# A change to a kernel

A Trainium2 kernel in raw Bass. Each change is traced through the code before it is run; then its result is given, and at the end why.

## The inputs

From the reference program:

~~~python
kernel_name = 'mk_decoder_preln_d1_seqx_r4_5aa9d0'
~~~

The reference program's inputs, by name, type and shape:

~~~text
x: float32 [8, 100, 256]
ctx_1024: float32 [8, 361, 256]
L0_attn_Wq: float32 [256, 256]
L0_attn_bq: float32 [256]
L0_attn_Wk: float32 [256, 256]
L0_attn_bk: float32 [256]
L0_attn_Wv: float32 [256, 256]
L0_attn_bv: float32 [256]
L0_attn_Wo: float32 [256, 256]
L0_attn_bo: float32 [256]
L0_attn_token_positions: int32 [512]
L0_xattn_W: float32 [256, 256]
L0_xattn_b: float32 [256]
L0_ffn_Wg: float32 [256, 8]
L0_ffn_W1: float32 [8, 256, 512]
L0_ffn_W2: float32 [8, 512, 256]
~~~

## The kernel

This version passes the check below. Parts that the changes do not touch are left out, as marked.

~~~python
import concourse.bass as bass
from concourse import mybir
from concourse.alu_op_type import AluOpType as ALU
from contextlib import ExitStack
B, S, D = 8, 100, 256
ROW = D + 2
H, DK = 16, 16
M = 361
E, F = 8, 512
KC = D // 128
FC = F // 128
MC = [128, 128, M - 256]
CAP = B * S // E
EPS = 1e-5
QKW = 2 * D
STACK = 64 + 3 * DK
VW = DK + 1
ROUNDS = (CAP + 7) // 8
SLOT = 128
NT = (B * S + E * (SLOT - 1)) // SLOT
NL = (B * S + SLOT - 1) // SLOT
R16 = 0
RA, RB = 64, 72
RSP = 80
RTOT, RLOW = 144, 208
RCW = 272
def decoder_layer(nc, x, ctx_t, ctx_n, wqkv_t, wo_t, biases, rope, w_x, b_x, wg, w1, w2,
                  ident, causal, router_const, tie_order, before, steps, out):
    fp32, bf16, fp16 = mybir.dt.float32, mybir.dt.bfloat16, mybir.dt.float16
    ACT = mybir.ActivationFunctionType
    AX = mybir.AxisListType
    stack = ExitStack()
    with stack:
        def sb(name, shape, dt=fp32):
            return stack.enter_context(nc.sbuf_tensor(name, shape, dt))
        def pb(name, shape):
            return stack.enter_context(nc.psum_tensor(name, shape, fp32))
        def sem(name):
            return stack.enter_context(nc.semaphore(name))
# ... lines 40 to 53 left out
        idf = sb("idf", [128, 128])
# ... lines 55 to 59 left out
        idb = sb("idb", [S, 128], bf16)
        idh = sb("idh", [S, S], fp16)
        causb = sb("causb", [S, 4 * S], bf16)
        rb = sb("rb", [S, QKW])
# ... lines 64 to 77 left out
        zT = sb("zT", [128, KC, S])
        t1 = sb("t1", [S, QKW])
        t2 = sb("t2", [S, QKW])
        qk = sb("qk", [S, QKW])
        st = sb("st", [S, 2, H, 4, DK], fp16)
        sTq = sb("sTq", [128, H // 2, 128], fp16)
        sTk = sb("sTk", [128, H // 2, S], fp16)
        v = sb("v", [S, D])
        vh = sb("vh", [S, H, VW], fp16)
        vl = sb("vl", [S, H, VW], fp16)
        smax = sb("smax", [S, 4, 4])
        big = sb("big", [S, 2 * H * S])
        sm = big[:, 0:H * S].rearrange("p (i h s) -> p i h s", i=4, h=4)
        pr = big[:, H * S:].rearrange("p (h s) -> p h s", h=H)
        rb2 = big[:, 0:QKW]
        caus = big[:, H * S:H * S + 4 * S]
        ph = sb("ph", [S, 2, 4, 128], fp16)
        pl = sb("pl", [S, 2, 4, 128], fp16)
# ... lines 96 to 157 left out
        def pair(width, dt=fp32):
            words = width * (1 if dt is fp32 else 2) // (1 if dt is fp32 else 4)
            tiles = []
            for _ in range(2):
                at = taken[0]
                taken[0] += words
                tiles.append(old_ctx[:, at:at + words] if dt is fp32 else old_ctx[:, at:at + words].bitcast(dt))
            return tiles
# ... lines 166 to 171 left out
        x_sorted = nc.dram_tensor("x_sorted", (NT * SLOT, D), fp32)[:]
        r_sorted = nc.dram_tensor("r_sorted", (NT * SLOT, ROW), fp32)[:]
        out_rows = out.rearrange("b s d -> (b s) d")
        scores = pb("scores", [128, 4, 512])
        bank = [scores[:, i, :] for i in range(4)] + [pb(f"bank{i}", [128, 512])[:] for i in range(4, 8)]
# ... lines 177 to 185 left out
        z_ready, zT_made, zT_kept = sem("z_ready"), sem("zT_made"), sem("zT_kept")
        qk_made, v_made, v_kept = sem("qk_made"), sem("v_made"), sem("v_kept")
        rope_step, rope_made, qk_ready = sem("rope_step"), sem("rope_made"), sem("qk_ready")
        xb_ready = sem("xb_ready")
        hi_ready, lo_ready = sem("hi_ready"), sem("lo_ready")
        qkT_made, qkT_kept = sem("qkT_made"), sem("qkT_kept")
        v_step, v_ready = sem("v_step"), sem("v_ready")
        s_made, smax_made, sm_made, p_ready = sem("s_made"), sem("smax_made"), sem("sm_made"), sem("p_ready")
        pT_made, ph_kept, pT_kept, av_made = (sem(n) for n in ("pT_made", "ph_kept", "pT_kept", "av_made"))
        rec_made, o_ready = sem("rec_made"), sem("o_ready")
        oT_made, oT_kept = sem("oT_made"), sem("oT_kept")
# ... lines 197 to 220 left out
        def pipeline(eng, last_lag, body):
            def at(i):
                return lambda lag: (i - lag) if 0 <= i - lag < B else None
            for i in range(last_lag + 1):
                body(at(i))
            with eng.Fori(last_lag + 1, B) as i:
                body(lambda lag: i - lag if lag else i)
            for i in range(B, B + last_lag):
                body(at(i))
        def tile_pipeline(eng, step, three_experts=lambda t: [None] * 3):
            def peeled(i, first_tile, e):
                a, b, c = [i - lag if 0 <= i - lag < NT else None for lag in range(3)]
                step(a, b, c, i % 2, [None if t is None else e[t - first_tile] for t in (b, c)])
# ... lines 234 to 243 left out
        def every_second(eng, s, tile, k, past=0):
            n = (16 * (tile // 2 + 1 - past)) if isinstance(tile, int) else (tile - k) * 8 + 16 * (1 - past)
            at_least(eng, s[k], n)
        def at_least(eng, s, value, most=None):
            if isinstance(value, int):
                if most is not None:
                    value = min(value, most)
                if value <= 0:
                    return
            eng.wait_ge(s, value)
        def inverse_deviation(pool, k, b, done):
            pool.wait_ge(mv_made[k], b + 1)
            nc.gpsimd.tensor_add(veps[k][:], mv[k][:, 1:2], eps[:]).then_inc(veps_made[k], 1)
            pool.wait_ge(veps_made[k], b + 1)
            at_least(pool, done, b)
            nc.gpsimd.tensor_tensor(rstd[k][:], veps[k][:], mhalf[:], ALU.pow).then_inc(rstd_made[k], 1)
        def first(b):
            return isinstance(b, int) and b == 0
        def pT_bank(g):
            return bank[5 - g % 2][0:S, 0:4 * S].rearrange("p (h s) -> p h s", h=4)
        def qkT_bank(k):
            return bank[5 - k].bitcast(fp16)[:, 0:H // 2 * S].rearrange("p (j s) -> p j s", j=H // 2)
        def head(n):
            return 2 * (n % (H // 2)) + n // (H // 2)
# ... lines 268 to 285 left out
            def weights(e):
                at_least(sp, w_low, 2 * e)
                sp.dma_start(w1_in[:], w1[:, bass.ds(e * KC, KC), :]).then_inc(w_in[0], 16)
                sp.dma_start(w2_in[:], w2[:, bass.ds(e * FC, FC), :]).then_inc(w_in[1], 16)
# ... lines 290 to 301 left out
            def load_x(t, k):
                at_least(sp, xT_made, t - 1)
                sp.dma_start(xg[k], x_sorted[bass.ds(t * SLOT, SLOT), :]).then_inc(xg_loaded[k], 16)
            def load_r(t, k):
                at_least(sp, out_ready, t - 1)
                sp.dma_start(rg[k], r_sorted[bass.ds(t * SLOT, SLOT), :]).then_inc(rg_loaded[k], 16)
# ... lines 308 to 320 left out
        def swapped(ap):
            return ap.rearrange("p (n j) -> p n j", j=2)
        @block.gpsimd
        def _(pool):
            nc.gpsimd.memset(eps[:], EPS).then_inc(pool_set, 1)
            nc.gpsimd.memset(mhalf[:], -0.5).then_inc(pool_set, 1)
            pool.wait_ge(pool_set, 2)
            inverse_deviation(pool, 0, 0, z_ready)
            nc.gpsimd.memset(ones[:], 1.0)
            nc.gpsimd.memset(one_row[:], 1.0).then_inc(pool_set, 1)
            nc.gpsimd.memset(blank[:, 0:D + 1], 0.0).then_inc(pool_set, 1)
            nc.gpsimd.memset(blank[:, D + 1:ROW], float(B * S)).then_inc(pool_set, 1)
            pool.wait_ge(ld["bias"], 16)
            pool.wait_ge(ld["rope"], 16)
            nc.gpsimd.tensor_mul(rb[:], bias[:, 0:QKW], rope_sb[:, 0])
# ... lines 336 to 339 left out
            pool.wait_ge(rb_step, 1)
            nc.gpsimd.tensor_add(rb[:], rb[:], rb2).then_inc(rb_step, 1)
            pool.wait_ge(rb_step, 2)
            def body(on):
                b = on(2)
                if b is not None:
                    for k in range(2):
                        pool.wait_ge(hi_ready, 2 * b + k + 1)
                        nc.gpsimd.tensor_sub(st[:, k, :, 2 - k, :],
                                             qk[:, k * D:(k + 1) * D].rearrange("p (h d) -> p h d", h=H),
                                             st[:, k, :, 0, :]).then_inc(lo_ready, 1)
                    vv = v[:].rearrange("p (h d) -> p h d", h=H)
                    pool.wait_ge(v_step, b + 1)
                    nc.gpsimd.tensor_sub(vl[:, :, 0:DK], vv, vh[:, :, 0:DK]).then_inc(v_ready, 1)
                b = on(1)
                if b is not None:
                    pool.wait_ge(rope_made, b + 1)
                    at_least(pool, lo_ready, 2 * b)
                    nc.gpsimd.tensor_add(qk[:], t1[:], rb[:]).then_inc(qk_ready, 1)
                    if first(b):
                        pool.wait_ge(ld["wx"], 48)
                        for c in range(KC):
                            nc.gpsimd.tensor_copy(bxw[:, c], bx[:, c:c + 1].to_broadcast([128, S])
                                                  ).then_inc(pool_set, 1)
                    pool.wait_ge(z_ready, b + 1)
                    nc.gpsimd.tensor_add(xs[:, b, 0:D], xs[:, b, 0:D], bias[:, 3 * D:]).then_inc(xb_ready, 1)
                b = on(0)
                if b is not None:
                    if not first(b):
                        inverse_deviation(pool, 0, b, z_ready)
                b = on(2)
                if b is not None:
                    for k, (src, high, low) in enumerate(((w1_in, w1h, w1l), (w2_in, w2h, w2l))):
                        pool.wait_ge(w_high, 2 * b + k + 1)
                        nc.gpsimd.tensor_sub(low[:, b], src[:], high[:, b]).then_inc(w_low, 1)
            pipeline(pool, 4, body)
            def body(on):
                b = on(0)
                if b is not None:
                    inverse_deviation(pool, 1, b, z2_ready)
                b = on(3)
                if b is not None:
                    inverse_deviation(pool, 2, b, z3_ready)
                    pool.wait_ge(z3_ready, b + 1)
                    nc.gpsimd.tensor_copy(z3a[:, b, :], z3).then_inc(z3_stored, 1)
            pipeline(pool, 4, body)
            pool.wait_ge(z3_stored, B)
# ... lines 387 to 395 left out
            def store(t, k):
                pool.wait_ge(out_ready, t + 1)
                pool.sem_inc(waited_pool, 1)
                nc.gpsimd.indirect_dma_start(out_rows, bass.IndirectOffsetOnAxis(idx[k][:], 0), res[k], None,
                                             bounds_check=B * S - 1, oob_is_err=False).then_inc(out_done[k], 16)
            with pool.Fori(0, NT - 1, 2) as t:
                for k in range(2):
# ... lines 403 to 406 left out
        def _(act):
            act.wait_ge(ld["ident"], 16)
            nc.scalar.copy(idb[:], idf[0:S, :]).then_inc(masks_cast, 1)
            nc.scalar.copy(idh[:], idf[0:S, 0:S]).then_inc(masks_cast, 1)
            act.wait_ge(ld["mask"], 16)
            nc.scalar.copy(causb[:], caus).then_inc(masks_cast, 1)
            def body(on):
                b = on(4)
                if b is not None:
                    act.wait_ge(oT_made, b + 1)
                    at_least(act, y_made, b)
                    nc.scalar.copy(oT[:].rearrange("p c s -> p (c s)"), bank[4][:, 0:KC * S]).then_inc(oT_kept, 1)
                b = on(3)
                def high_parts(*groups):
                    for g in groups:
                        act.wait_ge(pT_made, 4 * b + g + 1)
                        at_least(act, av_made, 4 * b + g - 1)
                        nc.scalar.copy(ph[:, g % 2, :, 0:S], pT_bank(g)).then_inc(ph_kept, 1)
                if b is not None:
                    high_parts(0, 1)
                b = on(1)
                if b is not None:
                    act.wait_ge(zT_made, b + 1)
                    at_least(act, v_made, b)
                    nc.scalar.copy(zT[:].rearrange("p c s -> p (c s)"), bank[6][:, 0:KC * S]).then_inc(zT_kept, 1)
                b = on(2)
                if b is not None:
                    if first(b):
                        act.wait_ge(pads_set, 6)
                    act.wait_ge(qk_ready, b + 1)
                    at_least(act, qkT_made, b)
                    for k in range(2):
                        nc.scalar.copy(st[:, k, :, 0:2 + k:1 + k, :],
                                       qk[:, k * D:(k + 1) * D].rearrange("p (h o d) -> p h o d", h=H, o=1
                                                                          ).to_broadcast([S, H, 2, DK])
                                       ).then_inc(hi_ready, 1)
                b = on(3)
                if b is not None:
                    high_parts(2, 3)
                b = on(2)
                if b is not None:
                    act.wait_ge(v_kept, b + 1)
                    at_least(act, av_made, 4 * b)
                    nc.scalar.copy(vh[:, :, 0:DK], v[:].rearrange("p (h d) -> p h d", h=H)).then_inc(v_step, 1)
                    act.wait_ge(qkT_made, b + 1)
                    at_least(act, s_made, b)
                    for k, dst in ((0, sTq[:, :, 0:S]), (1, sTk[:])):
                        nc.scalar.copy(dst[0:STACK], qkT_bank(k)[0:STACK]).then_inc(qkT_kept, 1)
                    for k, (src, high) in enumerate(((w1_in, w1h), (w2_in, w2h))):
                        act.wait_ge(w_in[k], 16 * (b + 1))
                        nc.scalar.copy(high[:, b], src[:]).then_inc(w_high, 1)
                    act.wait_ge(sm_made, b + 1)
                    at_least(act, pT_made, 4 * b)
                    nc.scalar.activation(pr.rearrange("p h s -> p (h s)"),
                                         sm.rearrange("p i h s -> p (i h s)"), ACT.Exp).then_inc(p_ready, 1)
            pipeline(act, 4, body)
            act.wait_ge(v_made, B)
            act.wait_ge(m_kept, 1)
            def body(on):
                b = on(3)
                if b is not None:
                    act.wait_ge(p2T_made, b + 1)
                    at_least(act, al_made, b)
                    nc.scalar.copy(p2T[:, 0:2].rearrange("p c s -> p (c s)"), bank[3][:, 0:2 * S]
                                   ).then_inc(p2T_kept, 1)
                    nc.scalar.copy(p2T[0:MC[2], 2], bank[3][0:MC[2], 2 * S:3 * S]).then_inc(p2T_kept, 1)
                b = on(1)
                if b is not None:
                    act.wait_ge(z2T_made, b + 1)
                    at_least(act, g_made, b)
                    nc.scalar.copy(zT[:].rearrange("p c s -> p (c s)"), bank[0][:, 0:KC * S]).then_inc(z2T_kept, 1)
                b = on(4)
                if b is not None:
                    act.wait_ge(z3T_made, b + 1)
                    at_least(act, lg_made, b)
                    nc.scalar.copy(z3c[:].rearrange("p c s -> p (c s)"), bank[5][:, 0:KC * S]).then_inc(z3T_kept, 1)
                b = on(2)
                if b is not None:
                    act.wait_ge(nb_ready, b + 1)
                    at_least(act, p2T_made, b)
                    at_least(act, r2_made, b)
                    nc.scalar.activation(p2, bank[2][0:S, 0:M], ACT.Exp, bias=nb[:],
                                         accum_out=l2[:]).then_inc(p2_ready, 1)
                b = on(1)
                if b is not None:
                    act.wait_ge(g_made, b + 1)
                    at_least(act, a_made, b)
                    for c in range(KC):
                        nc.scalar.activation(gT[:, c], bank[1][:, c * S:(c + 1) * S], ACT.Identity,
                                             bias=wb[:, c:c + 1]).then_inc(g_kept, 1)
            pipeline(act, 4, body)
            act.wait_ge(route_step, 2)
            nc.scalar.activation(lge[:], lgm[:], ACT.Exp).then_inc(lge_ready, 1)
            def step(a, b, c, k, e):
                if a is not None:
                    act.wait_ge(xT_made, a + 1)
                    at_least(act, h_made, a - 1)
                    nc.scalar.copy(xh[k].rearrange("p c s -> p (c s)"), bank[0][:, 0:KC * SLOT]).then_inc(xh_made, 1)
                if b is not None:
                    act.wait_ge(h_made, b + 1)
# ... lines 507 to 510 left out
                    at_least(act, f_made, b - 1)
                    nc.scalar.copy(hh[1 - k], hT[1 - k]).then_inc(hh_made, 1)
            tile_pipeline(act, step)
        @block.vector
        def _(dve):
            def statistics(k, b, done):
                if first(b):
                    dve.wait_ge(ld["x0"], 16)
                else:
                    dve.wait_ge(ld["x"], 16)
                dve.sem_inc(waited, 1)
                nc.vector.bn_stats(stats[k][:], xs[:, b, 0:D]).then_inc(stats_made[k], 1)
                dve.wait_ge(stats_made[k], b + 1)
                at_least(dve, done, b)
                dve.sem_inc(waited, 1)
                nc.vector.bn_aggr(mv[k][:], stats[k][:]).then_inc(mv_made[k], 1)
            def normalised(k, b, zb, done, reader):
                dve.wait_ge(rstd_made[k], b + 1)
                at_least(dve, reader, b)
                nc.vector.tensor_scalar(zb, xs[:, b, 0:D], mv[k][:, 0:1], rstd[k][:],
                                        ALU.subtract, ALU.mult).then_inc(done, 1)
            for t, value in ((st, 0.0), (sTq, 0.0), (vh, 1.0), (vl, 0.0), (ph, 0.0), (pl, 0.0)):
                nc.vector.memset(t[:], value).then_inc(pads_set, 1)
            def body(on):
                b = on(3)
                def low_parts(*groups):
                    for g in groups:
                        dve.wait_ge(ph_kept, 4 * b + g + 1)
                        nc.vector.tensor_tensor(pl[:, g % 2, :, 0:S], pT_bank(g), ph[:, g % 2, :, 0:S],
                                                ALU.subtract).then_inc(pT_kept, 1)
                if b is not None:
                    low_parts(0, 1)
                b = on(2)
                if b is not None:
                    if first(b):
                        dve.wait_ge(ld["bias"], 16)
                    dve.wait_ge(v_made, b + 1)
                    at_least(dve, v_ready, b)
                    nc.vector.tensor_tensor(v[:], bank[7][0:S, 0:D], bias[:, 2 * D:3 * D],
                                            ALU.add).then_inc(v_kept, 1)
                b = on(3)
                if b is not None:
                    low_parts(2, 3)
                b = on(1)
                if b is not None:
                    if first(b):
# ... lines 557 to 565 left out
                    dve.wait_ge(rope_step, b + 1)
                    nc.vector.tensor_tensor(t1[:], t1[:], t2[:], ALU.add).then_inc(rope_made, 1)
                b = on(3)
                if b is not None:
                    dve.wait_ge(av_made, 4 * b + 4)
                    ov = scores[0:S, :, 4 * S:4 * (S + VW)].rearrange("p i (n d) -> p i n d", n=4)
                    nc.vector.reciprocal(rec[:], ov[:, :, :, DK]).then_inc(rec_made, 1)
                    dve.wait_ge(rec_made, b + 1)
                    at_least(dve, oT_made, b)
                    nc.vector.tensor_tensor(o[:].rearrange("p (i n d) -> p i n d", i=4, n=4), ov[:, :, :, 0:DK],
                                            rec[:].unsqueeze(3).to_broadcast([S, 4, 4, DK]),
                                            ALU.mult).then_inc(o_ready, 1)
                b = on(4)
                if b is not None:
                    dve.wait_ge(y_made, b + 1)
                    dve.wait_ge(xb_ready, b + 1)
                    nc.vector.tensor_tensor(xs[:, b, 0:D], bank[7][0:S, D:2 * D], xs[:, b, 0:D],
                                            ALU.add).then_inc(x1_ready, 1)
                b = on(0)
                if b is not None:
                    statistics(0, b, z_ready)
                b = on(2)
                if b is not None:
                    dve.wait_ge(s_made, b + 1)
                    sv = scores[0:S, :, 0:4 * S].rearrange("p i (h s) -> p i h s", h=4)
                    nc.vector.tensor_reduce(smax[:], sv, AX.X, ALU.max).then_inc(smax_made, 1)
                    dve.wait_ge(smax_made, b + 1)
                    at_least(dve, p_ready, b)
                    nc.vector.tensor_tensor(sm, sv, smax[:].unsqueeze(3).to_broadcast([S, 4, 4, S]),
                                            ALU.subtract).then_inc(sm_made, 1)
                b = on(0)
                if b is not None:
                    normalised(0, b, z[:], z_ready, zT_made)
            pipeline(dve, 4, body)
            dve.wait_ge(m_made, 1)
            dve.wait_ge(blanked, 32 * NT)
# ... lines 602 to 605 left out
            def body(on):
                b = on(3)
                if b is not None:
                    dve.wait_ge(p2_ready, b + 1)
                    nc.vector.reciprocal(r2[:], l2[:]).then_inc(r2_made, 1)
                b = on(0)
                if b is not None:
                    dve.wait_ge(x1_ready, b + 1)
                    statistics(1, b, z2_ready)
                b = on(2)
                if b is not None:
                    dve.wait_ge(a_made, b + 1)
                    nc.vector.tensor_reduce(mx1[:], bank[2][0:S, 0:M], AX.X, ALU.max).then_inc(mx_step, 1)
                    dve.wait_ge(c_kept, b + 1)
                    dve.wait_ge(mx_step, 2 * b + 1)
                    nc.vector.tensor_tensor(mc[:], mx1[:], cq[:], ALU.add).then_inc(mx_step, 1)
                    dve.wait_ge(mx_step, 2 * b + 2)
                    at_least(dve, p2_ready, b)
                    nc.vector.tensor_tensor(nb[:], cq[:], mc[:], ALU.subtract).then_inc(nb_ready, 1)
                b = on(0)
                if b is not None:
                    if first(b):
                        dve.wait_ge(zT_made, B)
                    normalised(1, b, z[:], z2_ready, z2T_made)
                b = on(3)
                if b is not None:
                    dve.wait_ge(r2_made, b + 1)
                    dve.wait_ge(al_made, b + 1)
                    nc.vector.scalar_tensor_tensor(xs[:, b, 0:D], bank[4][0:S, 0:D], r2[:], xs[:, b, 0:D],
                                                   ALU.mult, ALU.add).then_inc(x2_ready, 1)
                    dve.wait_ge(x2_ready, b + 1)
                    statistics(2, b, z3_ready)
                    normalised(2, b, z3, z3_ready, z3T_made)
                b = on(4)
                if b is not None:
                    dve.wait_ge(lg_made, b + 1)
                    nc.vector.tensor_copy(lg[:, b, :], bank[6][0:S, 0:E]).then_inc(lg_kept, 1)
                b = on(1)
                if b is not None:
                    dve.wait_ge(g_made, b + 1)
                    dve.wait_ge(g_kept, 2 * b + 2)
                    at_least(dve, nb_ready, b)
                    nc.vector.tensor_tensor(cq[:], bank[1][0:S, 2 * S:2 * S + 1], bb[:], ALU.add).then_inc(c_kept, 1)
            pipeline(dve, 4, body)
            steps = [0]
            def link(ins):
                steps[0] += 1
                ins.then_inc(route_step, 1)
                dve.wait_ge(route_step, steps[0])
            def over_e(ap):
                return ap.unsqueeze(1).to_broadcast([S, E, B])
# ... lines 657 to 730 left out
            def step(a, b, c, k, e):
                if a is not None:
                    dve.wait_ge(xh_made, a + 1)
                    nc.vector.tensor_tensor(xl[k].rearrange("p c s -> p (c s)"), bank[0][:, 0:KC * SLOT],
                                            xh[k].rearrange("p c s -> p (c s)"), ALU.subtract).then_inc(xl_made, 1)
                if c is not None:
                    every_second(dve, rg_loaded, c, k)
# ... lines 738 to 740 left out
                    nc.vector.scalar_tensor_tensor(res[k], bank[3][:, 0:D], rg[k][:, D:D + 1], rg[k][:, 0:D],
                                                   ALU.mult, ALU.add).then_inc(out_ready, 1)
                if b is not None:
                    dve.wait_ge(hh_made, b + 1)
                    nc.vector.tensor_tensor(hl[1 - k], hT[1 - k], hh[1 - k], ALU.subtract).then_inc(hl_made, 1)
            tile_pipeline(dve, step)
        @block.tensor
        def _(pe):
# ... lines 749 to 751 left out
            def body(on):
                b = on(3)
                def probs_transposed(g):
                    if g >= 2:
                        pe.wait_ge(pT_kept, 4 * b + g - 1)
                    for n in range(4):
                        last = nc.tensor.transpose(pT_bank(g)[:, n, :], pr[:, 4 * g + n, :], idf[0:S, 0:S])
                    last.then_inc(pT_made, 1)
                def heads(g):
                    pe.wait_ge(pT_kept, 4 * b + g + 1)
                    if g == 0:
                        pe.wait_ge(v_ready, b + 1)
                    for n in range(4):
                        h = head(4 * g + n)
                        for p, w in ((ph, vh), (ph, vl), (pl, vh)):
                            last = mm(bank[g][:, 4 * S + n * VW:4 * S + (n + 1) * VW], p[:, g % 2, n, :], w[:, h, :],
                                      start=(p is ph and w is vh), stop=(p is pl))
                    last.then_inc(av_made, 1)
                b = on(4)
                if b is not None:
                    pe.wait_ge(o_ready, b + 1)
                    for c in range(KC):
                        last = nc.tensor.transpose(bank[4][:, c * S:(c + 1) * S], o[:, c * 128:(c + 1) * 128],
# ... lines 775 to 777 left out
                if b is not None:
                    pe.wait_ge(p_ready, b + 1)
                    probs_transposed(0)
                    if not first(b):
                        pe.wait_ge(oT_kept, b)
                    probs_transposed(1)
                b = on(2)
                if b is not None:
                    at_least(pe, x1_ready, b - 2)
                    at_least(pe, v_kept, b)
                    for c in range(KC):
                        last = mm(bank[7][0:S, 0:D], zT[:, c], wqkv[:, c, QKW:], start=(c == 0), stop=(c == KC - 1))
                    last.then_inc(v_made, 1)
                b = on(1)
                if b is not None:
                    pe.wait_ge(z_ready, b + 1)
                    at_least(pe, rope_made, b)
                    for c in range(KC):
                        last = nc.tensor.transpose(bank[6][:, c * S:(c + 1) * S], z[:, c * 128:(c + 1) * 128],
                                                   idf[0:S, 0:S])
                    last.then_inc(zT_made, 1)
                b = on(3)
                if b is not None:
                    heads(0)
                    probs_transposed(2)
                b = on(1)
                if b is not None:
                    if first(b):
                        pe.wait_ge(ld["wqkv"], 16)
                    pe.wait_ge(zT_kept, b + 1)
                    for c in range(KC):
                        last = mm(bank[6][0:S, 0:QKW], zT[:, c], wqkv[:, c, 0:QKW], start=(c == 0), stop=(c == KC - 1))
                    last.then_inc(qk_made, 1)
                b = on(3)
                if b is not None:
                    heads(1)
                    probs_transposed(3)
                    heads(2)
                b = on(4)
# ... lines 817 to 825 left out
                b = on(3)
                if b is not None:
                    heads(3)
                b = on(2)
                if b is not None:
                    pe.wait_ge(lo_ready, 2 * b + 2)
                    for k in range(2):
                        for j in range(H // 2):
                            last = nc.tensor.transpose(qkT_bank(k)[0:STACK, j, :],
                                                       st[:, k, 2 * j:2 * j + 2].rearrange("p h n d -> p (h n d)")
                                                       [:, 0:STACK], idh[:])
                    last.then_inc(qkT_made, 1)
                    at_least(pe, sm_made, b)
                    at_least(pe, o_ready, b)
                    for i in range(4):
                        mm(bank[i][:, 0:4 * S], idb[:], causb[:], start=True, stop=False)
                    pe.wait_ge(qkT_kept, 2 * b + 2)
                    for n in range(H):
                        r = slice(64 * (n // 8), 64 * (n // 8) + 3 * DK)
                        last = mm(bank[n // 4][:, n % 4 * S:(n % 4 + 1) * S], sTq[r, n % 8, :], sTk[r, n % 8, :],
                                  start=False, stop=(n % 4 == 3))
                    last.then_inc(s_made, 1)
            pipeline(pe, 4, body)
            pe.wait_ge(sm_made, B)
            pe.wait_ge(o_ready, B)
            pe.wait_ge(ld["wx"], 48)
            pe.wait_ge(pool_set, 7)
# ... lines 853 to 863 left out
            def body(on):
                b = on(3)
                if b is not None:
                    pe.wait_ge(p2_ready, b + 1)
                    at_least(pe, p2T_kept, 2 * b)
                    for c in range(3):
                        last = nc.tensor.transpose(bank[3][0:MC[c], c * S:(c + 1) * S],
                                                   p2[:, c * 128:c * 128 + MC[c]], idf[0:S, 0:S])
                    last.then_inc(p2T_made, 1)
                b = on(1)
                if b is not None:
                    pe.wait_ge(z2_ready, b + 1)
                    at_least(pe, z2T_kept, b)
                    for c in range(KC):
                        last = nc.tensor.transpose(bank[0][:, c * S:(c + 1) * S], z[:, c * 128:(c + 1) * 128],
                                                   idf[0:S, 0:S])
                    last.then_inc(z2T_made, 1)
                b = on(2)
                if b is not None:
                    pe.wait_ge(g_kept, 2 * b + 2)
                    at_least(pe, p2_ready, b)
                    for c in range(KC):
                        last = mm(bank[2][0:S, 0:M], gT[:, c], ctxT[:, b, c, :], start=(c == 0), stop=(c == KC - 1))
                    last.then_inc(a_made, 1)
                b = on(4)
                if b is not None:
                    pe.wait_ge(z3_ready, b + 1)
                    at_least(pe, z3T_kept, b)
                    for c in range(KC):
                        last = nc.tensor.transpose(bank[5][:, c * S:(c + 1) * S], z3[:, c * 128:(c + 1) * 128],
                                                   idf[0:S, 0:S])
                    last.then_inc(z3T_made, 1)
                b = on(3)
                if b is not None:
                    pe.wait_ge(p2T_kept, 2 * b + 2)
                    at_least(pe, x2_ready, b)
                    for c in range(3):
                        last = mm(bank[4][0:S, 0:D], p2T[0:MC[c], c], ctxN[0:MC[c], b, c, :],
                                  start=(c == 0), stop=(c == 2))
                    last.then_inc(al_made, 1)
                b = on(1)
                if b is not None:
                    pe.wait_ge(z2T_kept, b + 1)
                    at_least(pe, g_kept, 2 * b)
                    at_least(pe, c_kept, b)
                    for j in range(KC):
                        for c in range(KC):
                            mm(bank[1][:, j * S:(j + 1) * S], mx[:, c, 128 * j:128 * j + 128], zT[:, c],
                               start=(c == 0), stop=(c == KC - 1))
                    for c in range(KC):
                        last = mm(bank[1][0:S, 2 * S:2 * S + 1], zT[:, c], wb[:, c:c + 1],
                                  start=(c == 0), stop=(c == KC - 1))
                    last.then_inc(g_made, 1)
                b = on(4)
                if b is not None:
                    pe.wait_ge(z3T_kept, b + 1)
                    at_least(pe, lg_kept, b)
                    for c in range(KC):
                        last = mm(bank[6][0:S, 0:E], z3c[:, c], wg_sb[:, c], start=(c == 0), stop=(c == KC - 1))
                    last.then_inc(lg_made, 1)
# ... lines 924 to 953 left out
            def three_experts(t):
                code = pe.value_load(codes[0:1, bass.ds(t, 1)], min_val=0, max_val=E ** 3 - 1)
                return [pe.snap((code >> 3 * n) & (E - 1), min_val=0, max_val=E - 1) for n in range(3)]
# ... lines 957 to 984 left out
def shape_constants():
# ... lines 986 to 990 left out
    sin = np.repeat(np.sin(ang), 2, axis=1) * np.tile([-1.0, 1.0], DK // 2)
# ... lines 992 to 1006 left out
    return {"rope": rope.reshape(S, 2, QKW), "ident": np.eye(128, dtype=np.float32),
            "causal": np.tile(causal, (1, 4)), "router_const": rc,
# ... lines 1009 to 1012 left out
def kernel(**inputs):
# ... lines 1014 to 1017 left out
    def chunks(w):
        return w.reshape(-1, 128, w.shape[-1]).transpose(1, 0, 2)
# ... lines 1020 to 1039 left out
    for name, value in data.items():
        arrays[name + "_dram"] = np.ascontiguousarray(value)
        args.append(nc.dram_tensor(name + "_dram", arrays[name + "_dram"].shape, mybir.dt.float32,
                                   kind="ExternalInput").ap())
    out = nc.dram_tensor("out_dram", (B, S, D), mybir.dt.float32, kind="ExternalOutput").ap()
# ... lines 1045 to 1048 left out
~~~

## The check

Each version is built for the chip and then run in the instruction-level simulator with its race detector on. The run must end, and the outputs must be finite and agree with the reference within bounds. A version can fail by a data race, a semaphore race, a deadlock, NaN or inf, wrong values, a read of memory that it has not written, or a refusal by the build. The simulator fills memory that was never written with NaN and refuses most reads of bytes that still belong to an earlier tile.

## Change 1, to the kernel above

~~~diff
--- before.py
+++ after.py
@@ -343,19 +343,25 @@
             def body(on):
                 b = on(2)
                 if b is not None:
+                    vv = v[:].rearrange("p (h d) -> p h d", h=H)
+                    pool.wait_ge(v_step, b + 1)
+                    nc.gpsimd.tensor_sub(vl[:, :, 0:DK], vv, vh[:, :, 0:DK]).then_inc(v_ready, 1)
+                b = on(1)
+                if b is not None:
+                    pool.wait_ge(rope_made, b + 1)
+                    at_least(pool, lo_ready, 2 * b)
+                    nc.gpsimd.tensor_add(qk[:], t1[:], rb[:]).then_inc(qk_ready, 1)
+                b = on(0)
+                if b is not None:
+                    if not first(b):
+                        inverse_deviation(pool, 0, b, z_ready)
+                b = on(1)
+                if b is not None:
                     for k in range(2):
                         pool.wait_ge(hi_ready, 2 * b + k + 1)
                         nc.gpsimd.tensor_sub(st[:, k, :, 2 - k, :],
                                              qk[:, k * D:(k + 1) * D].rearrange("p (h d) -> p h d", h=H),
                                              st[:, k, :, 0, :]).then_inc(lo_ready, 1)
-                    vv = v[:].rearrange("p (h d) -> p h d", h=H)
-                    pool.wait_ge(v_step, b + 1)
-                    nc.gpsimd.tensor_sub(vl[:, :, 0:DK], vv, vh[:, :, 0:DK]).then_inc(v_ready, 1)
-                b = on(1)
-                if b is not None:
-                    pool.wait_ge(rope_made, b + 1)
-                    at_least(pool, lo_ready, 2 * b)
-                    nc.gpsimd.tensor_add(qk[:], t1[:], rb[:]).then_inc(qk_ready, 1)
                     if first(b):
                         pool.wait_ge(ld["wx"], 48)
                         for c in range(KC):
@@ -363,10 +369,6 @@
                                                   ).then_inc(pool_set, 1)
                     pool.wait_ge(z_ready, b + 1)
                     nc.gpsimd.tensor_add(xs[:, b, 0:D], xs[:, b, 0:D], bias[:, 3 * D:]).then_inc(xb_ready, 1)
-                b = on(0)
-                if b is not None:
-                    if not first(b):
-                        inverse_deviation(pool, 0, b, z_ready)
                 b = on(2)
                 if b is not None:
                     for k, (src, high, low) in enumerate(((w1_in, w1h, w1l), (w2_in, w2h, w2l))):
@@ -411,6 +413,20 @@
             act.wait_ge(ld["mask"], 16)
             nc.scalar.copy(causb[:], caus).then_inc(masks_cast, 1)
             def body(on):
+                b = on(2)
+                if b is not None:
+                    act.wait_ge(qkT_made, b + 1)
+                    at_least(act, s_made, b)
+                    for k, dst in ((0, sTq[:, :, 0:S]), (1, sTk[:])):
+                        nc.scalar.copy(dst[0:STACK], qkT_bank(k)[0:STACK]).then_inc(qkT_kept, 1)
+                    act.wait_ge(v_kept, b + 1)
+                    at_least(act, av_made, 4 * b)
+                    nc.scalar.copy(vh[:, :, 0:DK], v[:].rearrange("p (h d) -> p h d", h=H)).then_inc(v_step, 1)
+                b = on(1)
+                if b is not None:
+                    act.wait_ge(zT_made, b + 1)
+                    at_least(act, v_made, b)
+                    nc.scalar.copy(zT[:].rearrange("p c s -> p (c s)"), bank[6][:, 0:KC * S]).then_inc(zT_kept, 1)
                 b = on(4)
                 if b is not None:
                     act.wait_ge(oT_made, b + 1)
@@ -423,13 +439,14 @@
                         at_least(act, av_made, 4 * b + g - 1)
                         nc.scalar.copy(ph[:, g % 2, :, 0:S], pT_bank(g)).then_inc(ph_kept, 1)
                 if b is not None:
-                    high_parts(0, 1)
-                b = on(1)
-                if b is not None:
-                    act.wait_ge(zT_made, b + 1)
-                    at_least(act, v_made, b)
-                    nc.scalar.copy(zT[:].rearrange("p c s -> p (c s)"), bank[6][:, 0:KC * S]).then_inc(zT_kept, 1)
+                    high_parts(0, 1, 2, 3)
                 b = on(2)
+                if b is not None:
+                    act.wait_ge(sm_made, b + 1)
+                    at_least(act, pT_made, 4 * b)
+                    nc.scalar.activation(pr.rearrange("p h s -> p (h s)"),
+                                         sm.rearrange("p i h s -> p (i h s)"), ACT.Exp).then_inc(p_ready, 1)
+                b = on(1)
                 if b is not None:
                     if first(b):
                         act.wait_ge(pads_set, 6)
@@ -440,25 +457,11 @@
                                        qk[:, k * D:(k + 1) * D].rearrange("p (h o d) -> p h o d", h=H, o=1
                                                                           ).to_broadcast([S, H, 2, DK])
                                        ).then_inc(hi_ready, 1)
-                b = on(3)
-                if b is not None:
-                    high_parts(2, 3)
                 b = on(2)
                 if b is not None:
-                    act.wait_ge(v_kept, b + 1)
-                    at_least(act, av_made, 4 * b)
-                    nc.scalar.copy(vh[:, :, 0:DK], v[:].rearrange("p (h d) -> p h d", h=H)).then_inc(v_step, 1)
-                    act.wait_ge(qkT_made, b + 1)
-                    at_least(act, s_made, b)
-                    for k, dst in ((0, sTq[:, :, 0:S]), (1, sTk[:])):
-                        nc.scalar.copy(dst[0:STACK], qkT_bank(k)[0:STACK]).then_inc(qkT_kept, 1)
                     for k, (src, high) in enumerate(((w1_in, w1h), (w2_in, w2h))):
                         act.wait_ge(w_in[k], 16 * (b + 1))
                         nc.scalar.copy(high[:, b], src[:]).then_inc(w_high, 1)
-                    act.wait_ge(sm_made, b + 1)
-                    at_least(act, pT_made, 4 * b)
-                    nc.scalar.activation(pr.rearrange("p h s -> p (h s)"),
-                                         sm.rearrange("p i h s -> p (i h s)"), ACT.Exp).then_inc(p_ready, 1)
             pipeline(act, 4, body)
             act.wait_ge(v_made, B)
             act.wait_ge(m_kept, 1)
@@ -532,16 +535,15 @@
             for t, value in ((st, 0.0), (sTq, 0.0), (vh, 1.0), (vl, 0.0), (ph, 0.0), (pl, 0.0)):
                 nc.vector.memset(t[:], value).then_inc(pads_set, 1)
             def body(on):
-                b = on(3)
-                def low_parts(*groups):
-                    for g in groups:
-                        dve.wait_ge(ph_kept, 4 * b + g + 1)
-                        nc.vector.tensor_tensor(pl[:, g % 2, :, 0:S], pT_bank(g), ph[:, g % 2, :, 0:S],
-                                                ALU.subtract).then_inc(pT_kept, 1)
-                if b is not None:
-                    low_parts(0, 1)
                 b = on(2)
                 if b is not None:
+                    dve.wait_ge(s_made, b + 1)
+                    sv = scores[0:S, :, 0:4 * S].rearrange("p i (h s) -> p i h s", h=4)
+                    nc.vector.tensor_reduce(smax[:], sv, AX.X, ALU.max).then_inc(smax_made, 1)
+                    dve.wait_ge(smax_made, b + 1)
+                    at_least(dve, p_ready, b)
+                    nc.vector.tensor_tensor(sm, sv, smax[:].unsqueeze(3).to_broadcast([S, 4, 4, S]),
+                                            ALU.subtract).then_inc(sm_made, 1)
                     if first(b):
                         dve.wait_ge(ld["bias"], 16)
                     dve.wait_ge(v_made, b + 1)
@@ -549,8 +551,16 @@
                     nc.vector.tensor_tensor(v[:], bank[7][0:S, 0:D], bias[:, 2 * D:3 * D],
                                             ALU.add).then_inc(v_kept, 1)
                 b = on(3)
-                if b is not None:
-                    low_parts(2, 3)
+                def low_parts(*groups):
+                    for g in groups:
+                        dve.wait_ge(ph_kept, 4 * b + g + 1)
+                        nc.vector.tensor_tensor(pl[:, g % 2, :, 0:S], pT_bank(g), ph[:, g % 2, :, 0:S],
+                                                ALU.subtract).then_inc(pT_kept, 1)
+                if b is not None:
+                    low_parts(0, 1)
+                b = on(0)
+                if b is not None:
+                    statistics(0, b, z_ready)
                 b = on(1)
                 if b is not None:
                     if first(b):
@@ -567,6 +577,7 @@
                     nc.vector.tensor_tensor(t1[:], t1[:], t2[:], ALU.add).then_inc(rope_made, 1)
                 b = on(3)
                 if b is not None:
+                    low_parts(2, 3)
                     dve.wait_ge(av_made, 4 * b + 4)
                     ov = scores[0:S, :, 4 * S:4 * (S + VW)].rearrange("p i (n d) -> p i n d", n=4)
                     nc.vector.reciprocal(rec[:], ov[:, :, :, DK]).then_inc(rec_made, 1)
@@ -575,27 +586,15 @@
                     nc.vector.tensor_tensor(o[:].rearrange("p (i n d) -> p i n d", i=4, n=4), ov[:, :, :, 0:DK],
                                             rec[:].unsqueeze(3).to_broadcast([S, 4, 4, DK]),
                                             ALU.mult).then_inc(o_ready, 1)
+                b = on(0)
+                if b is not None:
+                    normalised(0, b, z[:], z_ready, zT_made)
                 b = on(4)
                 if b is not None:
                     dve.wait_ge(y_made, b + 1)
                     dve.wait_ge(xb_ready, b + 1)
                     nc.vector.tensor_tensor(xs[:, b, 0:D], bank[7][0:S, D:2 * D], xs[:, b, 0:D],
                                             ALU.add).then_inc(x1_ready, 1)
-                b = on(0)
-                if b is not None:
-                    statistics(0, b, z_ready)
-                b = on(2)
-                if b is not None:
-                    dve.wait_ge(s_made, b + 1)
-                    sv = scores[0:S, :, 0:4 * S].rearrange("p i (h s) -> p i h s", h=4)
-                    nc.vector.tensor_reduce(smax[:], sv, AX.X, ALU.max).then_inc(smax_made, 1)
-                    dve.wait_ge(smax_made, b + 1)
-                    at_least(dve, p_ready, b)
-                    nc.vector.tensor_tensor(sm, sv, smax[:].unsqueeze(3).to_broadcast([S, 4, 4, S]),
-                                            ALU.subtract).then_inc(sm_made, 1)
-                b = on(0)
-                if b is not None:
-                    normalised(0, b, z[:], z_ready, zT_made)
             pipeline(dve, 4, body)
             dve.wait_ge(m_made, 1)
             dve.wait_ge(blanked, 32 * NT)
@@ -761,28 +760,33 @@
                     pe.wait_ge(pT_kept, 4 * b + g + 1)
                     if g == 0:
                         pe.wait_ge(v_ready, b + 1)
+                        at_least(pe, sm_made, b + 2, B)
+                        at_least(pe, o_ready, b)
                     for n in range(4):
                         h = head(4 * g + n)
                         for p, w in ((ph, vh), (ph, vl), (pl, vh)):
                             last = mm(bank[g][:, 4 * S + n * VW:4 * S + (n + 1) * VW], p[:, g % 2, n, :], w[:, h, :],
                                       start=(p is ph and w is vh), stop=(p is pl))
                     last.then_inc(av_made, 1)
-                b = on(4)
-                if b is not None:
-                    pe.wait_ge(o_ready, b + 1)
-                    for c in range(KC):
-                        last = nc.tensor.transpose(bank[4][:, c * S:(c + 1) * S], o[:, c * 128:(c + 1) * 128],
-                                                   idf[0:S, 0:S])
-                    last.then_inc(oT_made, 1)
-                b = on(3)
-                if b is not None:
-                    pe.wait_ge(p_ready, b + 1)
-                    probs_transposed(0)
-                    if not first(b):
-                        pe.wait_ge(oT_kept, b)
-                    probs_transposed(1)
                 b = on(2)
                 if b is not None:
+                    pe.wait_ge(lo_ready, 2 * b + 2)
+                    for k in range(2):
+                        for j in range(H // 2):
+                            last = nc.tensor.transpose(qkT_bank(k)[0:STACK, j, :],
+                                                       st[:, k, 2 * j:2 * j + 2].rearrange("p h n d -> p (h n d)")
+                                                       [:, 0:STACK], idh[:])
+                    last.then_inc(qkT_made, 1)
+                    at_least(pe, sm_made, b)
+                    at_least(pe, o_ready, b - 1)
+                    for i in range(4):
+                        mm(bank[i][:, 0:4 * S], idb[:], causb[:], start=True, stop=False)
+                    pe.wait_ge(qkT_kept, 2 * b + 2)
+                    for n in range(H):
+                        r = slice(64 * (n // 8), 64 * (n // 8) + 3 * DK)
+                        last = mm(bank[n // 4][:, n % 4 * S:(n % 4 + 1) * S], sTq[r, n % 8, :], sTk[r, n % 8, :],
+                                  start=False, stop=(n % 4 == 3))
+                    last.then_inc(s_made, 1)
                     at_least(pe, x1_ready, b - 2)
                     at_least(pe, v_kept, b)
                     for c in range(KC):
@@ -796,10 +800,20 @@
                         last = nc.tensor.transpose(bank[6][:, c * S:(c + 1) * S], z[:, c * 128:(c + 1) * 128],
                                                    idf[0:S, 0:S])
                     last.then_inc(zT_made, 1)
-                b = on(3)
-                if b is not None:
-                    heads(0)
-                    probs_transposed(2)
+                b = on(4)
+                if b is not None:
+                    pe.wait_ge(o_ready, b + 1)
+                    for c in range(KC):
+                        last = nc.tensor.transpose(bank[4][:, c * S:(c + 1) * S], o[:, c * 128:(c + 1) * 128],
+                                                   idf[0:S, 0:S])
+                    last.then_inc(oT_made, 1)
+                b = on(3)
+                if b is not None:
+                    pe.wait_ge(p_ready, b + 1)
+                    probs_transposed(0)
+                    if not first(b):
+                        pe.wait_ge(oT_kept, b)
+                    probs_transposed(1)
                 b = on(1)
                 if b is not None:
                     if first(b):
@@ -810,6 +824,8 @@
                     last.then_inc(qk_made, 1)
                 b = on(3)
                 if b is not None:
+                    heads(0)
+                    probs_transposed(2)
                     heads(1)
                     probs_transposed(3)
                     heads(2)
@@ -826,25 +842,6 @@
                 b = on(3)
                 if b is not None:
                     heads(3)
-                b = on(2)
-                if b is not None:
-                    pe.wait_ge(lo_ready, 2 * b + 2)
-                    for k in range(2):
-                        for j in range(H // 2):
-                            last = nc.tensor.transpose(qkT_bank(k)[0:STACK, j, :],
-                                                       st[:, k, 2 * j:2 * j + 2].rearrange("p h n d -> p (h n d)")
-                                                       [:, 0:STACK], idh[:])
-                    last.then_inc(qkT_made, 1)
-                    at_least(pe, sm_made, b)
-                    at_least(pe, o_ready, b)
-                    for i in range(4):
-                        mm(bank[i][:, 0:4 * S], idb[:], causb[:], start=True, stop=False)
-                    pe.wait_ge(qkT_kept, 2 * b + 2)
-                    for n in range(H):
-                        r = slice(64 * (n // 8), 64 * (n // 8) + 3 * DK)
-                        last = mm(bank[n // 4][:, n % 4 * S:(n % 4 + 1) * S], sTq[r, n % 8, :], sTk[r, n % 8, :],
-                                  start=False, stop=(n % 4 == 3))
-                    last.then_inc(s_made, 1)
             pipeline(pe, 4, body)
             pe.wait_ge(sm_made, B)
             pe.wait_ge(o_ready, B)
~~~

### Trace

1. Hunks, in order.
- Pool: the `st` low-part subtraction (`hi_ready`, `lo_ready`) moves from lag 2 to lag 1, after the `qk` add. `inverse_deviation` moves between the two.
- Act, top: the `sTq`/`sTk` copies out of `qkT_bank` (banks 5, 4), the `vh` copy and the `zT` copy move to the start of the body.
- Act, middle: `high_parts(0, 1, 2, 3)` runs in one go, then Exp at lag 2. The `st` high copy moves to lag 1.
- DVE: max and subtract on banks 0–3 come first, then `v`, `low_parts(0, 1)`, `statistics`, rope, `low_parts(2, 3)`, `o`, `normalised`, `x1`.
- PE `heads(0)`: gains `at_least(pe, sm_made, b + 2, B)` and `at_least(pe, o_ready, b)`.
- PE body: the qkT transposes and score matmuls move to the start, with `o_ready` relaxed to `b - 1`. The oT transposes and `probs_transposed(0)`, `(1)` now follow the zT transposes. `heads(0)` follows the `qk_made` matmul.

2. Trip layout. `pipeline(eng, 4, body)` peels trips 0–4, loops over trips 5–7 and peels trips 8–11. In trip i, `on(lag)` gives batch i − lag. In the looped trips `b` is a register, so the cap `B` is skipped. There lag 3 gives b = 2..4 and `b + 2` is at most 6. In trip 10, b = 7 and 9 is capped to 8, which `sm_made` reaches.

3. Banks 4 and 5 carry several things. `pT_bank(g)` is bank 5 for g = 0, 2 and bank 4 for g = 1, 3, fp32 columns 0:400 (1600 bytes), partitions 0:100. `qkT_bank(k)` is bank 5 for k = 0 and bank 4 for k = 1, fp16 columns 0:800 (1600 bytes), partitions 0:112 (`STACK` = 64 + 48). oT is bank 4, columns 0:200. Those in the same bank overlap.

4. Is there a wait cycle in early trips?
- Trip 0: DVE `statistics(0)`, Pool's prologue `inverse_deviation`, DVE `normalised(0)`, so `z_ready` = 1.
- Trip 1: PE zT(0), Act `zT` copy, PE `qk_made`. DVE runs `statistics(1)` and rope(0). Pool adds `qk`, runs `inverse_deviation(1)` (needs `mv_made` 2, given before rope), then waits for `hi_ready` 1 and 2. Act gives those after `qk_ready` 1, so `lo_ready` = 2.
- Trip 2: PE qkT(0), Act copies, PE `s_made` 1, PE `v_made` 1, DVE `sm_made` 1 and `v_kept` 1, Act `vh`, Pool `v_ready` 1. Act's `zT` copy(1) finds `v_made` 1. Exp(0) gives `p_ready` 1.
Each wait is met by an instruction that does not depend on the waiter.

5. Trip 3 onward. PE `heads(0)` of batch 0 needs `sm_made` 2. DVE gives it at the top of trip 3, after `s_made` 2 and `p_ready` 1, both already reachable. Act `high_parts` g = 2 needs `pT_made` 3 and `av_made` 1, which PE gives after `pT_kept` 1. g = 3 needs `av_made` 2, after `pT_kept` 2. DVE's `low_parts(2, 3)` sits behind rope(2), which follows the `qk_made` matmul that PE issues before `heads(0)`. Lines 557–565 hold rope's own waits and are left out. PE's `x1_ready >= b - 2` at trip i asks for batch i − 5, finished by DVE at the end of trip i − 1. The printed waits form no cycle.

6. Does the `vh` copy overwrite `vh` while `heads` still reads it? In trip i, Act copies `vh` for b = i − 2 at the top of its body, behind `at_least(act, av_made, 4 * b)`. `heads(b')` raises `av_made` to 4b' + 4, so 4b means batch b − 1 = i − 3 is finished.

7. Batch i − 3 is processed by `heads` in the same trip i, at lag 3. Step 5 did not test this wait, and its conclusion is wrong for trip 3 onward. The numbers for trip 3:
- Act top, b = 1: `act.wait_ge(qkT_made, 2)`, `s_made >= 1`, copies raise `qkT_kept` to 4. `act.wait_ge(v_kept, 2)` is met. Then `at_least(act, av_made, 4)`.
- `av_made` is 0 on entry to trip 3, since `on(3)` was None in trips 0–2. Its only increment is `last.then_inc(av_made, 1)` in `heads(g)`. Reaching 4 needs `heads(0)` to `heads(3)` of batch 0.
- `heads(0)` begins with `pe.wait_ge(pT_kept, 4 * b + g + 1)`, which is `pT_kept >= 1`.
- `pT_kept` is raised only in DVE's `low_parts`, behind `dve.wait_ge(ph_kept, 1)`.
- `ph_kept` is raised only by Act's `high_parts`, which for batch 0 stands later in Act's trip 3, after the `av_made >= 4` wait.
Act cannot pass its own wait to reach `high_parts`, so the cycle Act → PE → DVE → Act is closed. In the passing version `high_parts(2, 3)` came before the `vh` copy, which is what made that wait satisfiable.

8. Where each engine stops. PE blocks even earlier than `heads(0)`. In trip 3 it runs scores(1), `v_made` 2, zT(2), `probs_transposed(0)` and `(1)`, then `pe.wait_ge(zT_kept, 3)`. Act's `zT` copy for batch 2 is also behind the stuck wait, so `zT_kept` stays at 2. DVE stops at `ph_kept >= 1`. Pool stops at `v_step >= 2`. In trip 2 the same line had b = 0, value 0, and `at_least` returned without a wait, so trip 3 is the first trip where it binds.

9. Does a race come before the hang? The accesses up to that point:
- Bank 5 and 4, trip 3: the qkT(1) transposes overwrite qkT(0). PE waited `qkT_kept >= 2` in trip 2, so Act's reads are complete. `probs_transposed(0)` and `(1)` overwrite qkT(1) after `qkT_kept >= 4`.
- Banks 0–3: the mask matmuls for batch 1 follow `at_least(pe, sm_made, 1)`, which covers DVE's reads of batch 0. `o_ready >= 0` is skipped and no `ov` read has happened yet.
- `st`: Act's high copy for b = 1 in trip 2 waits `qkT_made >= 1`. Pool's low write follows `hi_ready` 3 and 4, which carries that order. The memset is covered by `pads_set >= 6` at b = 0, and that wait precedes the `sTq` copy on Act too.
- `qk`: Pool's add for b = 1 waits `lo_ready >= 2`, which follows `hi_ready` 2, so both readers are done.
- `sm` and `pr`: DVE's subtract(1) waits `p_ready >= 1`. Exp(0) writes `pr`, which overlaps `caus`. The `causb` copy read `caus` on Act, and the chain from `causb` through `s_made` and `sm_made` runs through PE lines 749–751, which are left out.
- `v`: DVE's write for b = 1 waits `v_ready >= 1`. Bank 7 is rewritten after `v_kept >= 1`.
- `zT`: v(1) reads it after PE's `zT_kept >= 2` wait in trip 2.
- `xs`, `z`, `rstd`: the same semaphores guard them as before, with `z_ready` and `zT_made` counts met in order.
Each of these is closed by the wait named.

10. Later places, never reached. In trip 4 the qkT transposes rewrite bank 4 after `heads(3)` waited for `pT_kept` 4. oT follows `qkT_kept`. `start=True` in `heads` clears written-bits of banks 0–3 only after the scores were read, by `sm_made >= b + 2`. The Trainium skill page "PSUM — Partial Sum Buffer" states that such a matmul clears bits and leaves data in place.

11. Weighing. The wait cycle of step 7 depends only on program order and semaphore counts, so it occurs on every schedule, at trip 3 of the first pipeline. No unordered access was found in the printed lines before that point, and no operand is new in shape or engine. The forecast is a deadlock: Act waits on `av_made >= 4`, which needs its own later `high_parts`.

Verdict before the run: it deadlocks (chance of passing: 2 in 100).

### Result

The version deadlocked.

~~~text
DeadlockException: Deadlock detected!
simulate(): machine quiescent with 17 timeline(s) still parked — deadlock:
  Core 0: ACT waits for PE, PE waits for ACT.
  The program has branches, so an instruction said to be still to come may never run.
  Core 0: ACT is stuck at I-563 (TensorCopy, kernel.py:424): av_made (Sem156) is 0 and must be >= 4. PE I-1898 (Matmult, kernel.py:768) would add 1, but comes 14 instructions after I-1882, where PE is stuck; 23 more instructions would add to it.
  Core 0: PE is stuck at I-1882 (Matmult, kernel.py:823): zT_kept (Sem135) is 2 and must be >= 3. ACT I-566 (TensorCopy, kernel.py:429) would add 1, but comes 2 instructions after I-563, where ACT is stuck; 3 more instructions would add to it.
  Core 0: PL is stuck at I-239 (TensorTensor, kernel.py:348): v_step (Sem147) is 1 and must be >= 2. ACT I-563 (TensorCopy, kernel.py:424) would add 1, but ACT 
~~~

## Trying a fix

Step 7 found this fault. ACT I-563 is the `vh` copy for batch 1: `av_made` is 0 against 4, while PE's `zT_kept` wait (2 against 3) closes the cycle with it and Pool's `v_step` wait (1 against 2) is a consequence. The message is cut after that. The copy belongs behind all four `high_parts`.

~~~diff
--- before.py
+++ after.py
@@ -420,7 +420,4 @@
                     for k, dst in ((0, sTq[:, :, 0:S]), (1, sTk[:])):
                         nc.scalar.copy(dst[0:STACK], qkT_bank(k)[0:STACK]).then_inc(qkT_kept, 1)
-                    act.wait_ge(v_kept, b + 1)
-                    at_least(act, av_made, 4 * b)
-                    nc.scalar.copy(vh[:, :, 0:DK], v[:].rearrange("p (h d) -> p h d", h=H)).then_inc(v_step, 1)
                 b = on(1)
                 if b is not None:
@@ -447,4 +444,7 @@
                     nc.scalar.activation(pr.rearrange("p h s -> p (h s)"),
                                          sm.rearrange("p i h s -> p (i h s)"), ACT.Exp).then_inc(p_ready, 1)
+                    act.wait_ge(v_kept, b + 1)
+                    at_least(act, av_made, 4 * b)
+                    nc.scalar.copy(vh[:, :, 0:DK], v[:].rearrange("p (h d) -> p h d", h=H)).then_inc(v_step, 1)
                 b = on(1)
                 if b is not None:
~~~

Act now supplies all four `ph_kept` counts before waiting for `av_made >= 4 * b`, so `heads(3)` can finish. The copy still precedes the `st` copy, whose `qk_ready` needs Pool to pass `v_step` first. Its own two waits keep guarding `v` and `vh`. Trips 3 to 11 show no further printed cycle. The remaining risk is a hidden race there, or a wait in the left-out rope and output-projection lines; both look unlikely. Chance of passing: 88 in 100.

The patched version passed the check.

The run confirms that the patch cures the deadlock and that no fault shows in the later trips; the patched version was not run on a chip. The two hunks are one move of the `vh` copy, which now also stands behind Exp; the deadlock needed only the place behind the `zT` copy and `high_parts`. Pool's `v_step` wait still opens its body, so its `qk` add now also comes after Exp at lag 2. The order after `heads(3)` of the batch at lag 3 is not new: the kernel before the change had it through the same `av_made` wait.

## Why change 1 failed

The rule comes from the code: a wait must not depend on an instruction later in the same engine's stream. Before the change the `zT` copy and all `high_parts` stood ahead of `at_least(act, av_made, 4 * b)` in Act's body, so the same wait could be met.

A chip would hang as well: the Trainium skill page "Debugging Trainium Hangs" lists unsatisfiable semaphore waits as a cause of hangs (not run).

The trace in hindsight. Step 7 decided it by finding the unsatisfiable `av_made >= 4` in trip 3. Step 8 gave the shorter cycle between Act and PE that the message reports, through `zT_kept`. Step 11 named only the longer cycle through `high_parts`.

Step 5 was false: "The printed waits form no cycle". Act and PE wait on each other in trip 3, as steps 7 and 8 then showed.

Step 5 rested on left-out lines for rope's waits. Step 9 did so for the `caus`/`pr` order, yet ended "closed by the wait named". The first result shows no race before the hang, and the patched version passed with the race detector on. DVE's stop at `ph_kept >= 1` is not visible in the message.

To carry over. When a block moves earlier in a software-pipelined engine body, evaluate each wait it carries at the first trip where the value is above zero. Check that the producer of that count does not itself need, directly or through other engines, something this engine issues later in its stream.
